# A change to a kernel

A Trainium2 kernel in raw Bass. Each change is traced through the code before it is run; then its result is given, and at the end why.

## The inputs

From the reference program:

~~~python
kernel_name = 'mk_prb_d1_jaxref_r4_2d08ed'
~~~

The reference program's inputs, by name, type and shape:

~~~text
L0_attn_x: float32 [4, 1024, 256]
L0_attn_conv_w: float32 [256, 1, 4]
L0_attn_conv_b: float32 [256]
L0_attn_Wd: float32 [256, 256]
L0_attn_bd: float32 [256]
L0_attn_Wb: float32 [16, 256]
L0_attn_Wc: float32 [16, 256]
L0_attn_log_a: float32 [256, 16]
L0_attn_Wg: float32 [256, 256]
L0_attn_bg: float32 [256]
L0_attn_Wo: float32 [256, 256]
L0_attn_bo: float32 [256]
L0_ffn_kernel: float32 [256, 256]
L0_ffn_bias: float32 [256]
L0_ffn_a: float32 [256, 16]
L0_ffn_b: float32 [16, 256]
~~~

## The kernel

This version passes the check below. Parts that the changes do not touch are left out, as marked.

~~~python
from contextlib import ExitStack
import concourse.bass as bass
from concourse import mybir
ALU = mybir.AluOpType
ACT = mybir.ActivationFunctionType
AX = mybir.AxisListType
F32 = mybir.dt.float32
BF16 = mybir.dt.bfloat16
RMAX = bass.bass_isa.ReduceOp.max
P = 128
Q = 32
ROUND = 12582912.0
SPLIT = 6144.0
QMAX = 7.0
EPS = 1e-5
TILES = 8
FRONT_SLOTS = {0: [("T", 0), ("T", 1), ("X", 0)], 1: [("V", 0)], 2: [("V", 1)], 5: [("Z", 0), ("Z", 1)]}
AHEAD = {"T": 2, "V": 2, "Z": 2, "X": 1}
SIDE_SLOTS = {0: [("G", 0)], 1: [("C", 1), ("G", 1)], 3: [("C", 2)], 4: [("E", 0)], 5: [("C", 3)],
              7: [("C", 4), ("E", 1)]}
def build_layer(nc, x, conv_w, conv_b, Wd, bd, Wb, Wc, log_a, Wg, bg, Wo, bo, kern, bias, a, b_, out):
    NB, L, D = x.shape
    STATE = Wb.shape[0]
    TAPS = conv_w.shape[2]
    RANK = a.shape[1]
    PAD = TAPS - 1
    HALVES = D // P
    NQ = P // Q
    BLOCKS = HALVES * NQ
    QUADS = STATE // NQ
    CH = 512
    ROW_CHUNKS = L // CH
    NC = NB * ROW_CHUNKS
    TT = CH // P
    SEG = CH + 1
    RING = 5
    XRING = 4
    PARTS = 3
    BCR = 2 * STATE
    OUTS = TT // 2
    assert HALVES == 2 and QUADS * HALVES == TILES and BCR == 32 and ROW_CHUNKS == 2
    front_uses = [("T", 0, h) for h in range(HALVES)] + [("V", 0, h) for h in range(HALVES)]
    front_uses += [("T", 1, 0), ("T", 1, 1), ("Z", 0, 0), ("Z", 0, 1), ("X", 0, 0), ("V", 1, 0), ("V", 1, 1)]
    front_uses += [("Z", 1, 0), ("Z", 1, 1)]
    side_uses = [("ab", 0, 0), ("C", 0, 0)]
    for c in range(NC):
        for slot in range(TILES):
            front_uses += [(kind, c + AHEAD[kind], i) for kind, i in FRONT_SLOTS.get(slot, [])
                           if c + AHEAD[kind] < NC]
            for kind, i in SIDE_SLOTS.get(slot, []):
                if kind == "C" and 4 * c + i < 4 * NC:
                    side_uses.append(("C", c + i // 4, i % 4))
                elif kind in "GE" and c > 0:
                    side_uses.append((kind, c - 1, i))
    side_uses += [("G", NC - 1, 0), ("G", NC - 1, 1), ("E", NC - 1, 0), ("E", NC - 1, 1)]
    def front_use(kind, c, i):
        return divmod(front_uses.index((kind, c, i)), 2)[::-1]
    def side_use(kind, c, i):
        return divmod(side_uses.index((kind, c, i)), 2)[::-1]
    with ExitStack() as ctx:
        def sb(name, shape, dt=F32):
            return ctx.enter_context(nc.sbuf_tensor(name, shape, dt))
        def pb(name, shape, dt=F32):
            return ctx.enter_context(nc.psum_tensor(name, shape, dt))
        def sem(name):
            return ctx.enter_context(nc.semaphore(name))
        dt_rep = sb("dt_rep", [P, 2, BLOCKS, CH])
        u_rep = sb("u_rep", [P, 2, BLOCKS, CH])
        bc_parts = sb("bc_parts", [PARTS * BCR, 2, CH], BF16)
        c_sb = sb("c_sb", [P, QUADS, CH])
        xnT = sb("xnT", [P, XRING, HALVES, PAD + CH])
        decay = sb("decay", [P, 2, NQ, SEG])
        hbuf = sb("hbuf", [P, RING, NQ, SEG])
        h_state = sb("h_state", [P, QUADS, HALVES, NQ])
        yg = sb("yg", [P, HALVES, CH])
        xin = sb("xin", [P, 2, TT, D])
        xh = sb("xh", [P, HALVES, CH])
        xc = sb("xc", [P, 2, HALVES, CH])
# ... lines 79 to 84 left out
        WoT = sb("WoT", [P, HALVES, D])
        Wff = sb("Wff", [P, HALVES, D])
        WbcT = sb("WbcT", [P, HALVES, PARTS, BCR])
        taps = sb("taps", [P, HALVES * TAPS, P])
# ... lines 89 to 92 left out
        ones = sb("ones", [P, P], BF16)
        a_col = sb("a_col", [P, BLOCKS, QUADS])
        bd_col = sb("bd_col", [P, HALVES])
        bg_col = sb("bg_col", [P, HALVES])
# ... lines 97 to 112 left out
        kern_nat = room[:, 1536:2048]
        quant = room[:, 2048:2560]
        q_hi = room[:, 2560:3072]
        q_lo = room[:, 3072:3584]
# ... lines 117 to 121 left out
        aT = room2[0:RANK, 768:768 + D]
        la_nat = room2[:, 1024:1024 + BLOCKS * STATE].rearrange("p (k n) -> p k n", k=BLOCKS)
        pick_f = room2[0:PARTS * BCR, 1152:1152 + BCR]
        brow = room2[:, 1280:1536]
# ... lines 126 to 129 left out
        b_rest2 = room2[:, 2304:2560]
        spread_q = room2[:, 2560:2560 + NQ * P].rearrange("p (q n d) -> p q n d", q=NQ, n=NQ)
        y_ps = pb("y_ps", [P, HALVES, CH])
        b_ps = pb("b_ps", [P, 2, CH])
        side = pb("side", [P, 2, CH])
        front = pb("front", [P, 2, CH])
        cols_loaded = sem("cols_loaded")
# ... lines 137 to 153 left out
        taps_made = sem("taps_made")
        picks_made = sem("picks_made")
        bias_made = sem("bias_made")
        u0_filled = sem("u0_filled")
# ... lines 158 to 167 left out
        xc_ready = sem("xc_ready")
# ... lines 169 to 179 left out
        side_filled = [sem(f"side_filled{i}") for i in range(2)]
        side_drained = [sem(f"side_drained{i}") for i in range(2)]
# ... lines 182 to 191 left out
        SPREAD = 16 * NQ * NQ
        COLS = 4
        W_DMAS = 12
# ... lines 195 to 197 left out
        def wait_filled(eng, sems, use):
            bank, n = use
            eng.wait_ge(sems[bank], n + 1)
        def wait_free(eng, sems, use):
            bank, n = use
            if n > 0:
                eng.wait_ge(sems[bank], n)
        block = ctx.enter_context(nc.Block())
        @block.sync
        def _(sp):
            def load_x(c):
                if c >= 2:
                    wait_filled(sp, front_filled, front_use("T", c - 2, 1))
                sp.dma_start(xin[:, c % 2], x_chunk[c]).then_inc(x_loaded[c % 2], 16)
            def to_states(made, rep, c, done):
                for q in range(NQ):
                    for n4 in range(NQ):
                        dst = rep[Q * n4:Q * n4 + Q, c % 2, q:q + NQ + 1:NQ]
                        sp.dma_start(dst, made[Q * q:Q * q + Q]).then_inc(done, 16)
            def spread_dt(c):
                sp.wait_ge(dt_ready, HALVES * (c + 1))
                if c > 1:
                    sp.wait_ge(decay_ready, TILES * (c - 1))
                to_states(sp_lin, dt_rep, c, dt_spread)
            def spread_u(c):
                sp.wait_ge(u_ready, HALVES * (c + 1))
                if c > 1:
                    sp.wait_ge(inp_ready, TILES * (c - 1))
                to_states(sp_log, u_rep, c, u_spread)
            def load_res(c, j):
                if c > 0:
                    sp.wait_ge(out_stored[j], 16 * c)
                sp.dma_start(xres[:, j], x_pair[OUTS * c + j]).then_inc(xres_loaded[j], 16)
            def store(c, j):
                bank, n = side_use("E", c, j)
                sp.wait_ge(side_drained[bank], n + 1)
                sp.dma_start(out_pair[OUTS * c + j], xres[:, j]).then_inc(out_stored[j], 16)
            load_x(0)
# ... lines 236 to 247 left out
            for nat, w in ((wg_nat, Wg), (wo_nat, Wo)):
                sp.dma_start(nat, w.rearrange("(h p) d -> p h d", p=P)).then_inc(w_loaded, 16)
            for n4 in range(NQ):
                sp.dma_start(la_nat[Q * n4:Q * n4 + Q],
                             log_a.rearrange("(k p) n -> p k n", p=Q)).then_inc(w_loaded, 16)
# ... lines 253 to 280 left out
        def _(pool):
# ... lines 282 to 288 left out
            def inv_std(c):
                pool.wait_ge(ln_stats, c + 1)
                if c > 0:
                    pool.wait_ge(xn_ready, c)
                nc.gpsimd.tensor_tensor(rstd[:], var_eps[:], minus_half[:], ALU.pow).then_inc(rstd_ready, 1)
                pool.wait_ge(rstd_ready, c + 1)
                nc.gpsimd.tensor_tensor(nmr[:], neg_mean[:], rstd[:], ALU.mult).then_inc(nmr_ready, 1)
            def delta_of(c):
                for h in range(HALVES):
                    pool.wait_ge(sp_ready, HALVES * c + h + 1)
                    nc.gpsimd.tensor_tensor(sp_lin[:, h], sp_lin[:, h], sp_log[:, h],
                                            ALU.add).then_inc(dt_ready, 1)
            def u_of(c):
                for h in range(HALVES):
                    pool.wait_ge(dt_ready, HALVES * c + h + 1)
                    nc.gpsimd.tensor_tensor(sp_log[:, h], sp_lin[:, h], xc[:, c % 2, h],
                                            ALU.mult).then_inc(u_ready, 1)
            def times_c(c, i):
                t = TILES * c + i
                m, h = divmod(i, HALVES)
                if h == 0:
                    bank, n = side_use("C", c, m)
                    pool.wait_ge(side_drained[bank], n + 1)
                if c % ROW_CHUNKS < ROW_CHUNKS - 1:
                    pool.wait_ge(h_ready, TILES * (c // ROW_CHUNKS) + i + 1)
                else:
                    pool.wait_ge(scanned, t + 1)
                steps = hbuf[:, t % RING, :, 1:SEG]
                nc.gpsimd.tensor_tensor(steps, steps, c_sb[:, m].unsqueeze(1).broadcast_to([P, NQ, CH]),
                                        ALU.mult).then_inc(prod_ready, 1)
            inv_std(0)
            pool.wait_ge(absmax_own, 1)
            nc.gpsimd.partition_all_reduce(mx[:, 3:4], mx[:, 2:3], P, RMAX).then_inc(absmax_all, 1)
            inv_std(1)
            inv_std(2)
            for c in range(NC):
                for i in range(TILES):
                    if i == 2 and c + 3 < NC:
                        inv_std(c + 3)
                    if c == 0 and i == 1:
                        delta_of(1)
                    if i == 7 and c + 2 < NC:
                        delta_of(c + 2)
                    if i == (0 if c > 0 else 2) and c + 1 < NC:
                        u_of(c + 1)
                    if TILES * c + i + 1 < TILES * NC:
                        times_c(c, i)
        @block.scalar
        def _(act):
            def norm(c):
                act.wait_ge(nmr_ready, c + 1)
                for tt in range(TT):
                    ins = nc.scalar.activation(xin[:, c % 2, tt], xin[:, c % 2, tt], ACT.Identity,
                                               bias=nmr[:, tt:tt + 1], scale=rstd[:, tt:tt + 1])
                ins.then_inc(xn_ready, 1)
            def evict_T(c, h):
                use = front_use("T", c, h)
                wait_filled(act, front_filled, use)
                if h == 0 and c >= XRING:
                    wait_filled(act, side_filled, side_use("E", c - XRING, OUTS - 1))
                nc.scalar.copy(xnT[:, c % XRING, h, PAD:PAD + CH], front[:, use[0]]).then_inc(
                    front_drained[use[0]], 1)
            def pad(c):
                ahead = xnT[:, c % XRING, :, 0:PAD]
                if c % ROW_CHUNKS == 0:
                    nc.scalar.memzero(ahead).then_inc(pad_ready, 1)
                else:
                    nc.scalar.copy(ahead, xnT[:, (c - 1) % XRING, :, CH:CH + PAD]).then_inc(pad_ready, 1)
            def conv_act(c, h):
                use = front_use("V", c, h)
                if c >= 2 and h == 0:
                    act.wait_ge(u_ready, HALVES * (c - 1))
                    wait_filled(act, front_filled, front_use("X", c - 2, 0))
                if c >= 1:
                    act.wait_ge(xc_ready, HALVES * (c - 1) + h + 1)
                wait_filled(act, front_filled, use)
                nc.scalar.activation(xh[:, h], front[:, use[0]], ACT.Identity, bias=cb_col[:, h:h + 1])
                nc.scalar.activation(xc[:, c % 2, h], front[:, use[0]], ACT.Tanh,
                                     bias=cb_col[:, h:h + 1]).then_inc(front_drained[use[0]], 1)
            def softplus_exp(c, h):
                if c > 0 and h == 0:
                    act.wait_ge(dt_spread, SPREAD * c)
                if c > 1 and h == 0:
                    act.wait_ge(u_spread, SPREAD * (c - 1))
                if c == 1 and h == 0:
                    act.wait_ge(u0_filled, BLOCKS)
                use = front_use("Z", c, h)
                wait_filled(act, front_filled, use)
                nc.scalar.activation(sp_log[:, h], front[:, use[0]], ACT.Abs,
                                     bias=bd_col[:, h:h + 1]).then_inc(sp_abs, 1)
                nc.scalar.activation(sp_lin[:, h], front[:, use[0]], ACT.Relu,
                                     bias=bd_col[:, h:h + 1]).then_inc(front_drained[use[0]], 1)
                act.wait_ge(sp_abs, HALVES * c + h + 1)
                nc.scalar.activation(sp_log[:, h], sp_log[:, h], ACT.Exp, scale=-1.0).then_inc(sp_exp, 1)
            def softplus_log(c):
                for h in range(HALVES):
                    act.wait_ge(sp_exp, HALVES * c + h + 1)
                    nc.scalar.activation(sp_log[:, h], sp_log[:, h], ACT.Ln, bias=1.0).then_inc(sp_ready, 1)
            def bc_high(c):
                use = front_use("X", c, 0)
                if c >= 2:
                    wait_filled(act, side_filled, side_use("C", c - 2, QUADS - 1))
                wait_filled(act, front_filled, use)
                nc.scalar.copy(bc_parts[:, c % 2], front[0:PARTS * BCR, use[0]]).then_inc(bc_hi, 1)
            def make_decay(c, i):
                t = TILES * c + i
                m, h = divmod(i, HALVES)
                if i == 0:
                    act.wait_ge(dt_spread, SPREAD * (c + 1))
                if t >= 2:
                    act.wait_ge(scanned, t - 1)
                for q in range(NQ):
                    k = NQ * h + q
                    ins = nc.scalar.activation(decay[:, i % 2, q, 1:SEG], dt_rep[:, c % 2, k], ACT.Exp,
                                               scale=a_col[:, k, m:m + 1])
                ins.then_inc(decay_ready, 1)
            def copy_c(c, m):
                use = side_use("C", c, m)
                if c > 0:
                    act.wait_ge(prod_ready, TILES * (c - 1) + HALVES * (m + 1))
                wait_filled(act, side_filled, use)
                nc.scalar.copy(c_sb[:, m], side[:, use[0]]).then_inc(side_drained[use[0]], 1)
            def gate(c, h):
                use = side_use("G", c, h)
                wait_filled(act, side_filled, use)
                nc.scalar.activation(yg[:, h], side[:, use[0]], ACT.Tanh, scale=0.5,
                                     bias=bg_col[:, h:h + 1]).then_inc(side_drained[use[0]], 1)
            def drain_out(c, j):
                use = side_use("E", c, j)
                wait_filled(act, side_filled, use)
                nc.scalar.copy(xres[:, j].rearrange("p t d -> p (t d)"), side[:, use[0]]).then_inc(
                    side_drained[use[0]], 1)
            pad(0)
            norm(0)
            for h in range(HALVES):
                evict_T(0, h)
            norm(1)
            act.wait_ge(wd_transposed, 1)
            nc.scalar.copy(WdT[:].rearrange("p h d -> p (h d)"), y_ps[:, 0]).then_inc(w_evicted, 1)
            act.wait_ge(cols_halved, 1)
            act.wait_ge(w_loaded, 16 * W_DMAS)
            for n4 in range(NQ):
                src = la_nat[Q * n4:Q * n4 + Q].rearrange("p k (m n) -> p k m n", n=NQ)[:, :, :, n4]
                ins = nc.scalar.activation(a_col[Q * n4:Q * n4 + Q], src, ACT.Exp)
            ins.then_inc(a_exp, 1)
            for h in range(HALVES):
                conv_act(0, h)
            for h in range(HALVES):
                evict_T(1, h)
            pad(1)
            act.wait_ge(w_transposed, 1)
            nc.scalar.copy(WgT[:].rearrange("p h d -> p (h d)"), y_ps[:, 1]).then_inc(w_evicted, 1)
            nc.scalar.mul(WoT[:].rearrange("p h d -> p (h d)"), b_ps[:, 0], 0.5).then_inc(w_evicted, 1)
            for h in range(HALVES):
                softplus_exp(0, h)
            softplus_log(0)
            bc_high(0)
            conv_act(1, 0)
            for k in range(0, BLOCKS, 2):
                act.wait_ge(u0_filled, k + 1)
                nc.scalar.copy(u_rep[:, 0, k], y_ps[:, 0]).then_inc(u0_copied[0], 1)
            copy_c(0, 0)
            act.wait_ge(a_ready, 1)
            act.wait_ge(pool_memsets, 2)
            make_decay(0, 0)
            conv_act(1, 1)
            norm(2)
            for h in range(HALVES):
                softplus_exp(1, h)
            for c in range(NC):
                for i in range(TILES):
                    if i + 1 < TILES:
                        make_decay(c, i + 1)
                    if i == 0 and c > 1:
                        drain_out(c - 2, 1)
                    if i == 5 and c > 0:
                        drain_out(c - 1, 0)
                    if i in (2, 3) and c + 2 < NC:
                        conv_act(c + 2, i - 2)
                    for kind, m in SIDE_SLOTS.get(i, []):
                        if kind == "G" and c > 0:
                            gate(c - 1, m)
                        if kind == "C" and QUADS * c + m < QUADS * NC:
                            copy_c(c + m // QUADS, m % QUADS)
                    if i == 0 and c == 0:
                        softplus_log(1)
                    if i == 0 and c + 2 < NC:
                        for h in range(HALVES):
                            evict_T(c + 2, h)
                        pad(c + 2)
                    if i == 1 and c + 1 < NC:
                        bc_high(c + 1)
                    if i == 4 and c + 3 < NC:
                        norm(c + 3)
                    if i in (5, 6) and c + 2 < NC:
                        softplus_exp(c + 2, i - 5)
                    if i == 7 and c + 2 < NC:
                        softplus_log(c + 2)
                    if i + 1 == TILES and c + 1 < NC:
                        make_decay(c + 1, 0)
            drain_out(NC - 2, 1)
            for h in range(HALVES):
                gate(NC - 1, h)
            for j in range(OUTS):
                drain_out(NC - 1, j)
        @block.vector
        def _(dve):
            chain = [0]
            def link(ins):
                chain[0] += 1
                ins.then_inc(dve_chain, 1)
                dve.wait_ge(dve_chain, chain[0])
            def norm_stats(c):
                dve.wait_ge(x_loaded[c % 2], 16 * (c // 2 + 1))
                if c > 0:
                    dve.wait_ge(nmr_ready, c)
                for tt in range(TT):
                    ins = nc.vector.bn_stats(stats[:, tt], xin[:, c % 2, tt])
                ins.then_inc(ln_link, 1)
                dve.wait_ge(ln_link, 2 * c + 1)
                for tt in range(TT):
                    ins = nc.vector.bn_aggr(mv[:, tt], stats[:, tt])
                ins.then_inc(ln_link, 1)
                dve.wait_ge(ln_link, 2 * c + 2)
                nc.vector.tensor_scalar(var_eps[:], mv[:, :, 1], EPS, None, ALU.add)
                nc.vector.tensor_scalar(neg_mean[:], mv[:, :, 0], -1.0, None, ALU.mult).then_inc(ln_stats, 1)
            def silu(c, h):
                bank, n = front_use("V", c, h)
                dve.wait_ge(front_drained[bank], n + 1)
                nc.vector.scalar_tensor_tensor(out=xc[:, c % 2, h], in0=xc[:, c % 2, h], scalar=1.0,
                                               in1=xh[:, h], op0=ALU.add, op1=ALU.mult).then_inc(xc_ready, 1)
            def bc_split(c):
                bank, n = front_use("X", c, 0)
                dve.wait_ge(bc_hi, c + 1)
                nc.vector.tensor_tensor(bc_rest[:], front[0:2 * BCR, bank], bc_parts[0:2 * BCR, c % 2],
                                        ALU.subtract).then_inc(front_drained[bank], 1)
                dve.wait_ge(front_drained[bank], n + 1)
                nc.vector.tensor_copy(bc_parts[0:2 * BCR, c % 2], bc_rest[:]).then_inc(bc_mid, 1)
                dve.wait_ge(bc_mid, c + 1)
                nc.vector.tensor_tensor(bc_parts[0:BCR, c % 2], bc_rest[0:BCR], bc_parts[0:BCR, c % 2],
                                        ALU.subtract).then_inc(bc_ready, 1)
            def times_b(c, i):
                t = TILES * c + i
                m, h = divmod(i, HALVES)
                if i == 0 and c > 0:
                    dve.wait_ge(u_spread, SPREAD * c)
                if i < HALVES and c == 0:
                    for copied in u0_copied:
                        dve.wait_ge(copied, NQ // 2 * (i + 1))
                if h == 0:
                    dve.wait_ge(b_filled, QUADS * c + m + 1)
                if t >= RING:
                    dve.wait_ge(summed, t - RING + 1)
                tile = hbuf[:, t % RING]
                if c % ROW_CHUNKS == 0:
                    nc.vector.memset(tile[:, :, 0:1], 0.0)
                else:
                    nc.vector.tensor_copy(tile[:, :, 0], h_state[:, m, h])
                nc.vector.tensor_tensor(tile[:, :, 1:SEG], u_rep[:, c % 2, NQ * h:NQ * h + NQ],
                                        b_ps[:, m % 2].unsqueeze(1).broadcast_to([P, NQ, CH]),
                                        ALU.mult).then_inc(inp_ready, 1)
            def scan(c, i):
                t = TILES * c + i
                dve.wait_ge(inp_ready, t + 1)
                dve.wait_ge(decay_ready, t + 1)
                tile = hbuf[:, t % RING].rearrange("p s l -> p (s l)")
                nc.vector.tensor_tensor_scan(tile, decay[:, i % 2].rearrange("p s l -> p (s l)"), tile, 0.0,
                                             ALU.mult, ALU.add).then_inc(scanned, 1)
            def keep_state(c, i):
                t = TILES * c + i
                m, h = divmod(i, HALVES)
                dve.wait_ge(scanned, TILES * c + i + 1)
                nc.vector.tensor_copy(h_state[:, m, h], hbuf[:, t % RING, :, CH]).then_inc(h_ready, 1)
            def last_product():
                i = TILES - 1
                t = TILES * (NC - 1) + i
                bank, n = side_use("C", NC - 1, QUADS - 1)
                dve.wait_ge(side_drained[bank], n + 1)
                dve.wait_ge(scanned, t + 1)
                steps = hbuf[:, t % RING, :, 1:SEG]
                nc.vector.tensor_tensor(steps, steps, c_sb[:, QUADS - 1].unsqueeze(1).broadcast_to([P, NQ, CH]),
                                        ALU.mult).then_inc(last_prod_ready, 1)
            def gate_y(c, h):
                bank, n = side_use("G", c, h)
                dve.wait_ge(side_drained[bank], n + 1)
                dve.wait_ge(summed, TILES * (c + 1) - HALVES + h + 1)
                nc.vector.scalar_tensor_tensor(out=yg[:, h], in0=yg[:, h], scalar=1.0, in1=y_ps[:, h],
                                               op0=ALU.add, op1=ALU.mult).then_inc(y_gated, 1)
            nc.vector.memset(ones[:], 1.0)
            nc.vector.memset(bias_parts[:], 0.0)
# ... lines 579 to 592 left out
            nc.vector.scalar_tensor_tensor(out=mx[:, 2:3], in0=mx[:, 1:2], scalar=-1.0, in1=mx[:, 0:1],
                                           op0=ALU.mult, op1=ALU.max).then_inc(absmax_own, 1)
            link(nc.vector.tensor_tensor(pick_f, ident[0:96, 0:32], ident[0:96, 32:64], ALU.add))
            link(nc.vector.tensor_tensor(pick_f, pick_f, ident[0:96, 64:96], ALU.add))
            nc.vector.tensor_copy(pick[:], pick_f.unsqueeze(2).broadcast_to([PARTS * BCR, BCR, Q]))
            nc.vector.tensor_copy(spread_q, ident[:].rearrange("p (q d) -> p q d", q=NQ).unsqueeze(2)
                                  .broadcast_to([P, NQ, NQ, Q]))
            link(nc.vector.tensor_tensor(sum_n4[:], ident[:, 0:Q], ident[:, Q:2 * Q], ALU.add))
            link(nc.vector.tensor_tensor(sum_n4[:], sum_n4[:], ident[:, 2 * Q:3 * Q], ALU.add))
            nc.vector.tensor_tensor(sum_n4[:], sum_n4[:], ident[:, 3 * Q:4 * Q], ALU.add).then_inc(picks_made, 1)
            dve.wait_ge(absmax_all, 1)
            s0, s_neg, s_lo, s_res, s_q, s_inv, ns_hi, ns_lo = (scale[:, i:i + 1] for i in range(8))
# ... lines 605 to 607 left out
            link(nc.vector.scalar_tensor_tensor(out=s_res, in0=scale_hi[:], scalar=-QMAX, in1=mx[:, 3:4],
                                                op0=ALU.mult, op1=ALU.add))
            link(nc.vector.scalar_tensor_tensor(out=s_res, in0=s_lo, scalar=-QMAX, in1=s_res,
                                                op0=ALU.mult, op1=ALU.add))
            link(nc.vector.scalar_tensor_tensor(out=s_q, in0=s_res, scalar=1.0 / QMAX, in1=s0,
                                                op0=ALU.mult, op1=ALU.add))
            link(nc.vector.reciprocal(s_inv, s_q))
            link(nc.vector.tensor_copy(scale_hi[:], s_q))
            link(nc.vector.tensor_tensor(ns_lo, scale_hi[:], s_q, ALU.subtract))
            link(nc.vector.tensor_scalar(ns_hi, scale_hi[:], -1.0, None, ALU.mult))
            link(nc.vector.tensor_scalar(s_neg, s_q, -1.0, None, ALU.mult))
            link(nc.vector.tensor_scalar(quant, kern_nat, s_inv, None, ALU.mult))
            link(nc.vector.tensor_scalar(q_hi, quant, SPLIT, None, ALU.add))
            link(nc.vector.tensor_scalar(q_hi, q_hi, -SPLIT, None, ALU.add))
            link(nc.vector.tensor_tensor(q_lo, quant, q_hi, ALU.subtract))
            link(nc.vector.scalar_tensor_tensor(out=q_res, in0=q_hi, scalar=ns_hi, in1=kern_nat,
                                                op0=ALU.mult, op1=ALU.add))
            link(nc.vector.scalar_tensor_tensor(out=q_res, in0=q_hi, scalar=ns_lo, in1=q_res,
                                                op0=ALU.mult, op1=ALU.add))
            link(nc.vector.scalar_tensor_tensor(out=q_res, in0=q_lo, scalar=s_neg, in1=q_res,
                                                op0=ALU.mult, op1=ALU.add))
            link(nc.vector.scalar_tensor_tensor(out=quant, in0=q_res, scalar=s_inv, in1=quant,
                                                op0=ALU.mult, op1=ALU.add))
            link(nc.vector.tensor_scalar(quant, quant, ROUND, None, ALU.add))
            link(nc.vector.tensor_scalar(quant, quant, -ROUND, -QMAX - 1.0, ALU.add, ALU.max))
            link(nc.vector.tensor_scalar(quant, quant, QMAX, s_q, ALU.min, ALU.mult))
            for h in range(HALVES):
                silu(0, h)
            dve.wait_ge(bca_transposed, 1)
            for part in range(PARTS):
                ins = nc.vector.tensor_copy(WbcT[:, :, part],
                                            b_ps[:, 1, 0:HALVES * BCR].rearrange("p (h r) -> p h r", h=HALVES))
            ins.then_inc(wbc_evicted, 1)
            nc.vector.tensor_copy(aT, b_ps[0:RANK, 1, 128:128 + D]).then_inc(aT_evicted, 1)
            dve.wait_ge(a_exp, 1)
            nc.vector.tensor_scalar(a_col[:], a_col[:], -1.0, None, ALU.mult).then_inc(a_ready, 1)
            use = side_use("ab", 0, 0)
            wait_filled(dve, side_filled, use)
            nc.vector.tensor_tensor(Wff[:].rearrange("p h d -> p (h d)"), quant, side[:, use[0]],
                                    ALU.add).then_inc(side_drained[use[0]], 1)
            dve.wait_ge(w_loaded, 16 * W_DMAS)
            link(nc.vector.tensor_tensor(brow, brow, brow2, ALU.add))
            link(nc.vector.tensor_copy(b_hi, brow))
            link(nc.vector.tensor_tensor(b_rest, brow, b_hi, ALU.subtract))
            link(nc.vector.tensor_copy(b_mid, b_rest))
            link(nc.vector.tensor_tensor(b_rest2, b_rest, b_mid, ALU.subtract))
            for part, src in enumerate((b_hi, b_mid, b_rest2)):
                r = slice(32 * part, 32 * part + 1)
                ins = nc.vector.tensor_copy(bias_parts[r], src[r].unsqueeze(1).broadcast_to([1, 2, D]))
            ins.then_inc(bias_made, 1)
            norm_stats(2)
            for h in range(HALVES):
                dve.wait_ge(sp_ready, h + 1)
                nc.vector.tensor_tensor(sp_lin[:, h], sp_lin[:, h], sp_log[:, h], ALU.add).then_inc(dt_ready, 1)
            for h in range(HALVES):
                dve.wait_ge(dt_ready, h + 1)
                nc.vector.tensor_tensor(sp_log[:, h], sp_lin[:, h], xc[:, 0, h], ALU.mult).then_inc(u_ready, 1)
            bc_split(0)
            silu(1, 0)
            for k in range(1, BLOCKS, 2):
                dve.wait_ge(u0_filled, k + 1)
                nc.vector.tensor_copy(u_rep[:, 0, k], y_ps[:, 1]).then_inc(u0_copied[1], 1)
            times_b(0, 0)
            silu(1, 1)
            for c in range(NC):
                keeps = c % ROW_CHUNKS < ROW_CHUNKS - 1
                for i in range(TILES):
                    scan(c, i)
                    if i + 1 < TILES:
                        times_b(c, i + 1)
                    if keeps:
                        keep_state(c, i)
                    if c > 0 and i == 2:
                        for h in range(HALVES):
                            gate_y(c - 1, h)
                    if i == 0 and c + 3 < NC:
                        norm_stats(c + 3)
                    if i == 1 and c + 1 < NC:
                        bc_split(c + 1)
                    if i in (2, 3) and c + 2 < NC:
                        silu(c + 2, i - 2)
                    if i + 1 == TILES and c + 1 < NC:
                        times_b(c + 1, 0)
            last_product()
            for h in range(HALVES):
                gate_y(NC - 1, h)
        @block.tensor
        def _(pe):
            def transposes(c):
                pe.wait_ge(xn_ready, c + 1)
                for h in range(HALVES):
                    use = front_use("T", c, h)
                    wait_free(pe, front_drained, use)
                    for tt in range(TT):
                        ins = nc.tensor.transpose(front[:, use[0], tt * P:(tt + 1) * P],
                                                  xin[:, c % 2, tt, h * P:(h + 1) * P], ident[:])
                    ins.then_inc(front_filled[use[0]], 1)
            def conv(c, h):
                use = front_use("V", c, h)
                wait_free(pe, front_drained, use)
                pe.wait_ge(pad_ready, c + 1)
                for j in range(TAPS):
                    ins = nc.tensor.matmul(front[:, use[0]], taps[:, h * TAPS + j],
                                           xnT[:, c % XRING, h, j:j + CH], start=(j == 0), stop=(j == TAPS - 1))
                ins.then_inc(front_filled[use[0]], 1)
            def delta(c, e):
                use = front_use("Z", c, e)
                pe.wait_ge(xc_ready, HALVES * (c + 1))
                wait_free(pe, front_drained, use)
                for h in range(HALVES):
                    ins = nc.tensor.matmul(front[:, use[0]], WdT[:, h, e * P:(e + 1) * P], xc[:, c % 2, h],
                                           start=(h == 0), stop=(h == HALVES - 1))
                ins.then_inc(front_filled[use[0]], 1)
            def proj_bc(c):
                use = front_use("X", c, 0)
                wait_free(pe, front_drained, use)
                for h in range(HALVES):
                    ins = nc.tensor.matmul(front[0:PARTS * BCR, use[0]], WbcT[:, h].rearrange("p a r -> p (a r)"),
                                           xc[:, c % 2, h], start=(h == 0), stop=(h == HALVES - 1))
                ins.then_inc(front_filled[use[0]], 1)
            def fill_b(c, m):
                if m == 0:
                    pe.wait_ge(bc_ready, c + 1)
                if QUADS * c + m >= 2:
                    pe.wait_ge(inp_ready, TILES * c + HALVES * (m - 1))
                nc.tensor.matmul(b_ps[:, m % 2], pick[:, NQ * m:NQ * m + NQ].rearrange("r a q -> r (a q)"),
                                 bc_parts[:, c % 2], start=True, stop=True).then_inc(b_filled, 1)
            def fill_c(c, m):
                use = side_use("C", c, m)
                wait_free(pe, side_drained, use)
                row = STATE + NQ * m
                nc.tensor.matmul(side[:, use[0]], pick[:, row:row + NQ].rearrange("r a q -> r (a q)"),
                                 bc_parts[:, c % 2], start=True, stop=True).then_inc(side_filled[use[0]], 1)
            def sum_states(c, i):
                t = TILES * c + i
# ... lines 743 to 745 left out
                if c == 0 and m == 0:
                    pe.wait_ge(u0_copied[h], BLOCKS // 2)
                if t + 1 < TILES * NC:
                    pe.wait_ge(prod_ready, t + 1)
                else:
                    pe.wait_ge(last_prod_ready, 1)
                for q in range(NQ):
                    ins = nc.tensor.matmul(y_ps[Q * q:Q * q + Q, h], sum_n4[:], hbuf[:, t % RING, q, 1:SEG],
                                           start=(m == 0), stop=(m == QUADS - 1))
                ins.then_inc(summed, 1)
            def gate(c, e):
                use = side_use("G", c, e)
                wait_free(pe, side_drained, use)
                for h in range(HALVES):
                    ins = nc.tensor.matmul(side[:, use[0]], WgT[:, h, e * P:(e + 1) * P],
                                           xnT[:, c % XRING, h, PAD:PAD + CH],
                                           start=(h == 0), stop=(h == HALVES - 1))
                ins.then_inc(side_filled[use[0]], 1)
            def out_product_x(c, j):
                use = side_use("E", c, j)
                wait_free(pe, side_drained, use)
                nc.tensor.matmul(side[:, use[0]], ones[:], bias_parts[:].rearrange("p t d -> p (t d)"),
                                 start=True, stop=False)
                for tt in range(2):
                    tok = (2 * j + tt) * P
                    for h in range(HALVES):
                        nc.tensor.matmul(side[:, use[0], tt * D:(tt + 1) * D],
                                         xnT[:, c % XRING, h, PAD + tok:PAD + tok + P], Wff[:, h],
                                         start=False, stop=False)
                pe.wait_ge(xres_loaded[j], 16 * (c + 1))
                nc.tensor.matmul(side[:, use[0]], ident[:], xres[:, j].rearrange("p t d -> p (t d)"),
                                 start=False, stop=False)
            def out_product_y(c, j):
                use = side_use("E", c, j)
                pe.wait_ge(y_gated, HALVES * (c + 1))
                for tt in range(2):
                    tok = (2 * j + tt) * P
                    for h in range(HALVES):
                        ins = nc.tensor.matmul(side[:, use[0], tt * D:(tt + 1) * D], yg[:, h, tok:tok + P],
                                               WoT[:, h], start=False, stop=(tt == 1 and h == HALVES - 1))
                ins.then_inc(side_filled[use[0]], 1)
            def transpose_w(dst, nat):
                for h in range(HALVES):
                    for e in range(HALVES):
                        ins = nc.tensor.transpose(dst[:, h * D + e * P:h * D + (e + 1) * P],
                                                  nat[:, e, h * P:(h + 1) * P], ident[:])
                return ins
# ... lines 793 to 804 left out
            for h in range(HALVES):
                ins = nc.tensor.transpose(b_ps[0:RANK, 1, 128 + h * P:128 + (h + 1) * P], a_nat[:, h], ident[:])
            ins.then_inc(bca_transposed, 1)
            transpose_w(y_ps[:, 1], wg_nat)
            transpose_w(b_ps[:, 0], wo_nat).then_inc(w_transposed, 1)
            pe.wait_ge(w_evicted, 1)
            for e in range(HALVES):
                delta(0, e)
            pe.wait_ge(wbc_evicted, 1)
            proj_bc(0)
            pe.wait_ge(aT_evicted, 1)
            use = side_use("ab", 0, 0)
            for h in range(HALVES):
                ins = nc.tensor.matmul(side[:, use[0], h * D:(h + 1) * D], aT[:, h * P:(h + 1) * P], b_nat,
                                       start=True, stop=True)
            ins.then_inc(side_filled[use[0]], 1)
            conv(1, 0)
            pe.wait_ge(w_evicted, 3)
            for k in range(BLOCKS):
                h, q = divmod(k, NQ)
                pe.wait_ge(u_ready, h + 1)
                if k == 0:
                    pe.wait_ge(picks_made, 1)
                if k >= 2:
                    pe.wait_ge(u0_copied[k % 2], k // 2)
                nc.tensor.matmul(y_ps[:, k % 2], spread_q[:, q].rearrange("p n d -> p (n d)"),
                                 sp_log[:, h], start=True, stop=True).then_inc(u0_filled, 1)
            fill_b(0, 0)
            fill_c(0, 0)
            conv(1, 1)
            for e in range(HALVES):
                delta(1, e)
            for c in range(NC):
                for i in range(TILES):
                    t = TILES * c + i
                    if i % HALVES == 0 and t + 2 < TILES * NC:
                        m = i // HALVES + 1
                        fill_b(c + m // QUADS, m % QUADS)
                    for kind, m in SIDE_SLOTS.get(i, []):
                        if kind == "C" and QUADS * c + m < QUADS * NC:
                            fill_c(c + m // QUADS, m % QUADS)
                        if kind == "G" and c > 0:
                            gate(c - 1, m)
                    if t >= 3:
                        sum_states((t - 3) // TILES, (t - 3) % TILES)
                    for kind, k in FRONT_SLOTS.get(i, []):
                        if kind == "Z" and c + 2 < NC:
                            delta(c + 2, k)
                        if kind == "T" and k == 0 and c + 2 < NC:
                            transposes(c + 2)
                        if kind == "X" and c + 1 < NC:
                            proj_bc(c + 1)
                        if kind == "V" and c + 2 < NC:
                            conv(c + 2, k)
                    for kind, j in SIDE_SLOTS.get(i, []):
                        if kind == "E" and c > 0:
                            if c == 1 and j == 0:
                                pe.wait_ge(bias_made, 1)
                            out_product_x(c - 1, j)
                            out_product_y(c - 1, j)
            for e in range(HALVES):
                gate(NC - 1, e)
            for j in range(OUTS):
                out_product_x(NC - 1, j)
            for i in range(TILES - 3, TILES):
                sum_states(NC - 1, i)
            for j in range(OUTS):
                out_product_y(NC - 1, j)
_INS = ['L0_attn_x', 'L0_attn_conv_w', 'L0_attn_conv_b', 'L0_attn_Wd', 'L0_attn_bd', 'L0_attn_Wb', 'L0_attn_Wc',
        'L0_attn_log_a', 'L0_attn_Wg', 'L0_attn_bg', 'L0_attn_Wo', 'L0_attn_bo', 'L0_ffn_kernel', 'L0_ffn_bias',
        'L0_ffn_a', 'L0_ffn_b']
def kernel(**inputs):
    import numpy as _np
# ... lines 878 to 882 left out
    for name in _INS:
        v = _np.ascontiguousarray(inputs[name])
        arrays[f"in_{name}_dram"] = v
        args.append(nc.dram_tensor(f"in_{name}_dram", v.shape, _mybir.dt.from_np(v.dtype), kind="ExternalInput").ap())
    shape = inputs['L0_attn_x'].shape
    args.append(nc.dram_tensor("out_0_dram", shape, _mybir.dt.float32, kind="ExternalOutput").ap())
# ... lines 889 to 892 left out
~~~

## The check

Each version is built for the chip and then run in the instruction-level simulator with its race detector on. The run must end, and the outputs must be finite and agree with the reference within bounds. A version can fail by a data race, a semaphore race, a deadlock, NaN or inf, wrong values, a read of memory that it has not written, or a refusal by the build. The simulator fills memory that was never written with NaN and refuses most reads of bytes that still belong to an earlier tile. The race detector takes semaphore waits and drains, with what follows from them, as order. Queue order serves between TensorE's matmuls and transposes, except in the row-tile case below; on another engine it does not order a compute instruction's write after an earlier compute instruction's read, whatever the distance. It also counts as data races, when nothing orders them, two engines on one PSUM bank and 32-partition quadrant, reads included; two matmuls from different row tiles of one tiling mode into one bank and quadrant; and two Pool instructions in which different Q7 cores both read or both write the same 16 partitions, the cores being counted from each operand's start partition. A wait on an engine's compute instruction covers its earlier compute instructions. Most reads of SBUF or PSUM bytes last written under another tensor's name are refused, padding included.

## Change 1, to the kernel above

~~~diff
--- before.py
+++ after.py
@@ -41,12 +41,13 @@
     assert HALVES == 2 and QUADS * HALVES == TILES and BCR == 32 and ROW_CHUNKS == 2
     front_uses = [("T", 0, h) for h in range(HALVES)] + [("V", 0, h) for h in range(HALVES)]
     front_uses += [("T", 1, 0), ("T", 1, 1), ("Z", 0, 0), ("Z", 0, 1), ("X", 0, 0), ("V", 1, 0), ("V", 1, 1)]
-    front_uses += [("Z", 1, 0), ("Z", 1, 1)]
     side_uses = [("ab", 0, 0), ("C", 0, 0)]
     for c in range(NC):
         for slot in range(TILES):
             front_uses += [(kind, c + AHEAD[kind], i) for kind, i in FRONT_SLOTS.get(slot, [])
                            if c + AHEAD[kind] < NC]
+            if c == 0 and slot == 0:
+                front_uses += [("Z", 1, 0), ("Z", 1, 1)]
             for kind, i in SIDE_SLOTS.get(slot, []):
                 if kind == "C" and 4 * c + i < 4 * NC:
                     side_uses.append(("C", c + i // 4, i % 4))
@@ -325,11 +326,11 @@
                 for i in range(TILES):
                     if i == 2 and c + 3 < NC:
                         inv_std(c + 3)
-                    if c == 0 and i == 1:
+                    if c == 0 and i == 3:
                         delta_of(1)
                     if i == 7 and c + 2 < NC:
                         delta_of(c + 2)
-                    if i == (0 if c > 0 else 2) and c + 1 < NC:
+                    if i == (0 if c > 0 else 4) and c + 1 < NC:
                         u_of(c + 1)
                     if TILES * c + i + 1 < TILES * NC:
                         times_c(c, i)
@@ -443,18 +444,19 @@
                 softplus_exp(0, h)
             softplus_log(0)
             bc_high(0)
-            conv_act(1, 0)
-            for k in range(0, BLOCKS, 2):
+            def copy_u0(k):
                 act.wait_ge(u0_filled, k + 1)
                 nc.scalar.copy(u_rep[:, 0, k], y_ps[:, 0]).then_inc(u0_copied[0], 1)
+            copy_u0(0)
+            copy_u0(2)
+            conv_act(1, 0)
             copy_c(0, 0)
+            copy_u0(4)
+            copy_u0(6)
+            norm(2)
             act.wait_ge(a_ready, 1)
             act.wait_ge(pool_memsets, 2)
             make_decay(0, 0)
-            conv_act(1, 1)
-            norm(2)
-            for h in range(HALVES):
-                softplus_exp(1, h)
             for c in range(NC):
                 for i in range(TILES):
                     if i + 1 < TILES:
@@ -471,6 +473,11 @@
                         if kind == "C" and QUADS * c + m < QUADS * NC:
                             copy_c(c + m // QUADS, m % QUADS)
                     if i == 0 and c == 0:
+                        conv_act(1, 1)
+                    if i == 1 and c == 0:
+                        for h in range(HALVES):
+                            softplus_exp(1, h)
+                    if i == 2 and c == 0:
                         softplus_log(1)
                     if i == 0 and c + 2 < NC:
                         for h in range(HALVES):
@@ -641,10 +648,6 @@
             nc.vector.tensor_copy(aT, b_ps[0:RANK, 1, 128:128 + D]).then_inc(aT_evicted, 1)
             dve.wait_ge(a_exp, 1)
             nc.vector.tensor_scalar(a_col[:], a_col[:], -1.0, None, ALU.mult).then_inc(a_ready, 1)
-            use = side_use("ab", 0, 0)
-            wait_filled(dve, side_filled, use)
-            nc.vector.tensor_tensor(Wff[:].rearrange("p h d -> p (h d)"), quant, side[:, use[0]],
-                                    ALU.add).then_inc(side_drained[use[0]], 1)
             dve.wait_ge(w_loaded, 16 * W_DMAS)
             link(nc.vector.tensor_tensor(brow, brow, brow2, ALU.add))
             link(nc.vector.tensor_copy(b_hi, brow))
@@ -656,6 +659,10 @@
                 ins = nc.vector.tensor_copy(bias_parts[r], src[r].unsqueeze(1).broadcast_to([1, 2, D]))
             ins.then_inc(bias_made, 1)
             norm_stats(2)
+            use = side_use("ab", 0, 0)
+            wait_filled(dve, side_filled, use)
+            nc.vector.tensor_tensor(Wff[:].rearrange("p h d -> p (h d)"), quant, side[:, use[0]],
+                                    ALU.add).then_inc(side_drained[use[0]], 1)
             for h in range(HALVES):
                 dve.wait_ge(sp_ready, h + 1)
                 nc.vector.tensor_tensor(sp_lin[:, h], sp_lin[:, h], sp_log[:, h], ALU.add).then_inc(dt_ready, 1)
@@ -663,12 +670,15 @@
                 dve.wait_ge(dt_ready, h + 1)
                 nc.vector.tensor_tensor(sp_log[:, h], sp_lin[:, h], xc[:, 0, h], ALU.mult).then_inc(u_ready, 1)
             bc_split(0)
-            silu(1, 0)
-            for k in range(1, BLOCKS, 2):
+            def copy_u0(k):
                 dve.wait_ge(u0_filled, k + 1)
                 nc.vector.tensor_copy(u_rep[:, 0, k], y_ps[:, 1]).then_inc(u0_copied[1], 1)
+            copy_u0(1)
+            copy_u0(3)
             times_b(0, 0)
-            silu(1, 1)
+            silu(1, 0)
+            copy_u0(5)
+            copy_u0(7)
             for c in range(NC):
                 keeps = c % ROW_CHUNKS < ROW_CHUNKS - 1
                 for i in range(TILES):
@@ -680,6 +690,8 @@
                     if c > 0 and i == 2:
                         for h in range(HALVES):
                             gate_y(c - 1, h)
+                    if i == 0 and c == 0:
+                        silu(1, 1)
                     if i == 0 and c + 3 < NC:
                         norm_stats(c + 3)
                     if i == 1 and c + 1 < NC:
@@ -820,20 +832,18 @@
             ins.then_inc(side_filled[use[0]], 1)
             conv(1, 0)
             pe.wait_ge(w_evicted, 3)
+            pe.wait_ge(picks_made, 1)
             for k in range(BLOCKS):
                 h, q = divmod(k, NQ)
                 pe.wait_ge(u_ready, h + 1)
-                if k == 0:
-                    pe.wait_ge(picks_made, 1)
                 if k >= 2:
                     pe.wait_ge(u0_copied[k % 2], k // 2)
                 nc.tensor.matmul(y_ps[:, k % 2], spread_q[:, q].rearrange("p n d -> p (n d)"),
                                  sp_log[:, h], start=True, stop=True).then_inc(u0_filled, 1)
-            fill_b(0, 0)
-            fill_c(0, 0)
+                if k == NQ - 1:
+                    fill_b(0, 0)
+                    fill_c(0, 0)
             conv(1, 1)
-            for e in range(HALVES):
-                delta(1, e)
             for c in range(NC):
                 for i in range(TILES):
                     t = TILES * c + i
@@ -856,6 +866,9 @@
                             proj_bc(c + 1)
                         if kind == "V" and c + 2 < NC:
                             conv(c + 2, k)
+                    if t == 0:
+                        for e in range(HALVES):
+                            delta(1, e)
                     for kind, j in SIDE_SLOTS.get(i, []):
                         if kind == "E" and c > 0:
                             if c == 1 and j == 0:
~~~

### Trace

1. The hunks in order.
- Use list: `("Z",1,0)`, `("Z",1,1)` move from before the loop to after the slot 0 entries of c=0. This renumbers the `front` banks 0/1 and the `front_filled`/`front_drained` counts.
- Pool: `delta_of(1)` moves to i=3 and `u_of(1)` to i=4. These touch `sp_lin`, `sp_log` and `xc`.
- ACT prologue: the u0 copies are split around `conv_act(1, 0)` and `copy_c(0, 0)`. `conv_act(1,1)` and `softplus_exp(1,h)` leave it, and `norm(2)` moves earlier.
- ACT loop, c=0: `conv_act(1,1)` at i=0, both `softplus_exp(1,h)` at i=1, `softplus_log(1)` at i=2.
- DVE: the `Wff` add moves after `norm_stats(2)` (side bank 0).
- DVE: the u0 copies are split around `times_b(0, 0)` and `silu(1, 0)`.
- DVE loop: `silu(1, 1)` moves to c=0, i=0, after `scan`, `times_b(0,1)` and `keep_state`.
- PE prologue: the `picks_made` wait is hoisted, `fill_b(0,0)` and `fill_c(0,0)` move to k=3, and `delta(1,e)` is removed.
- PE loop: `delta(1,e)` is issued at t=0, after `proj_bc(1)`.

2. Numbering of `front`. Eleven entries precede the loop: T00 0, T01 1, V00 2, V01 3, T10 4, T11 5, Z00 6, Z01 7, X00 8, V10 9, V11 10. Then come T20 11, T21 12, X10 13, Z10 14, Z11 15, V20 16, V21 17. The bank is index mod 2 and n is index div 2. T20 is bank 1 n=5, T21 bank 0 n=6, X10 bank 1 n=6, Z10 bank 0 n=7, Z11 bank 1 n=7. PE at t=0 issues `transposes(2)`, `proj_bc(1)`, `delta(1,0)`, `delta(1,1)`, then V20 at i=1. List and PE issue order agree.

3. Does the interleaved u0 chain progress? QUADS is 4 and BLOCKS is 8.
- PE k=2 needs `u0_copied[0]` ≥ 1, from ACT `copy_u0(0)`. PE k=3 needs `u0_copied[1]` ≥ 1, from DVE `copy_u0(1)`, issued after `bc_split(0)`.
- `fill_b(0,0)` then needs `bc_ready` ≥ 1, given by `bc_split(0)`. `fill_c(0,0)` is side index 1, bank 1 n=0, so it has no wait.
- k=4 and k=5 need counts of 2, from `copy_u0(2)` and `copy_u0(3)`.
- k=6 needs `u0_copied[0]` ≥ 3. ACT first passes `conv_act(1,0)` (filled by `conv(1,0)`) and `copy_c(0,0)` (filled at k=3), then copies block 4.
- k=7 needs `u0_copied[1]` ≥ 3. DVE first passes `times_b(0,0)`, which needs both counts ≥ 2 and `b_filled` ≥ 1, then `silu(1,0)`, then block 5.
The prologue therefore completes.

4. `Wff` after the move. `fill_c(0,0)` uses side bank 1 while the `ab` product is in side bank 0, so the later drain blocks nothing there. The next bank 0 use is C01, index 2, n=1. `wait_free` asks `side_drained[0]` ≥ 1, which is the `Wff` add itself. This closes.

5. `xc` chunk 1. `proj_bc` reads `xc[:, c % 2, h]` and holds no wait on `xc_ready`. Previously `delta(1,e)` ran earlier on PE with `pe.wait_ge(xc_ready, HALVES * (c + 1))`, that is ≥ 4, and covered it. That wait now comes after `proj_bc(1)`. Is there another path from the silu writes?
- `silu(1,0)` precedes DVE `copy_u0(5)`, the third increment of `u0_copied[1]`, which PE awaits at k=7. Half 0 is ordered.
- `silu(1,1)` writes `xc[:, 1, 1]` inside the DVE loop at i=0. PE waits between k=7 and `proj_bc(1)` are: `front_drained[0]` ≥ 5 (X00) and `pad_ready` for `conv(1,1)`; `xn_ready` ≥ 3 (ACT `norm(2)`, through Pool from `norm_stats(2)`, before `silu`); `front_drained[1]` ≥ 5 (ACT, V10); `front_drained[0]` ≥ 6 (ACT, V11); `front_drained[1]` ≥ 6 (ACT, `evict_T(2,0)`).

6. Could the ACT increments carry `silu(1,1)` indirectly? ACT runs `make_decay(0,1)`, `conv_act(1,1)`, then `evict_T(2,0)`. The decay has t=1, so it takes no `scanned` wait. `conv_act(1,1)` waits `xc_ready` ≥ 2, the chunk 0 silus. `evict_T(2,0)` waits only for its fill. None carries `xc_ready` = 4. The tanh write of `xc[:,1,1]` is covered, but the in-place silu write is not.
In the other direction, `silu(1,1)` waits `front_drained[0]` ≥ 6, set by `conv_act(1,1)`, which owes nothing to PE's X10 matmul. PE's second `proj_bc(1)` matmul and DVE's write to the same bytes are unordered. The Trainium skill states that engines are independent and synchronise only through semaphores. This is a data race.

7. Do both sides run? PE has all its waits as above. DVE has `scan(0,0)` with `decay_ready` ≥ 1, and `times_b(0,1)` with both `u0_copied` at 4, since ACT block 6 and DVE block 7 are done. `keep_state(0,0)` waits on its own scan. Then `silu(1,1)` runs. Both accesses occur. DVE has a scan over 4*513 columns and a product ahead of the silu, so the matmul may well read tanh values.

8. Does the rest finish? `delta(1,0)` needs `xc_ready` ≥ 4 and `front_drained[0]` ≥ 7 (`evict_T(2,1)`), and both come. `delta(1,1)` needs `front_drained[1]` ≥ 7. The seventh bank 1 drain is X10, by `bc_split(1)`, which waits `bc_hi` ≥ 2 from `bc_high(1)`.
On ACT at i=1, `copy_c(0,1)` and `softplus_exp(1,1)` both precede `bc_high(1)`. `softplus_exp(1,1)` waits for Z11 to be filled, which is `delta(1,1)`. `copy_c(0,1)` waits for `fill_c(0,1)`, which PE issues only at i=1, behind `delta(1,1)`. PE waits for DVE, DVE for ACT and ACT for PE. This is a deadlock on every schedule, if the run gets that far.

9. Pool. `delta_of(1)` before `times_c(0,3)` needs `sp_ready` from `softplus_log(1)` at ACT i=2. `u_of(1)` follows at i=4 and needs that sum. Neither adds a fault before the cycle in step 8. Part of `sum_states` is left out, but it starts at t=3, beyond the cycle.

10. Two faults are certain. The unordered pair of step 6, `proj_bc(1)` against `silu(1,1)`, executes before PE sticks: `delta(1,1)` sits behind `proj_bc(1)`, and `delta(1,0)` ahead of it needs `xc_ready` = 4, so the silu has already run. With the race detector on, the race should be met first. The deadlock of step 8 is next, and would be the report if races were only listed after a finished run. The forecast is a data race.

Verdict before the run: it fails with a data race (chance of passing: 2 in 100).

### Result

The version failed with a data race.

~~~text
RaceCondition: Single-core race (core 0)
WRITE(xc) without proper synchronization with prior op READ(xc) which is PE instruction #77, but this WRITE is only synchronized with PE instructions through #66.
Prior Instruction I-2460 :  PE Matmult out=[dt.float32@front_set+512:[[1024, 96], [1, 512]]] in=[dt.float32@xc_set+1536:[[2048, 128], [1, 512]], dt.float32@WbcT_set+96:[[192, 128], [1, 96]]] start_tensor_calc=False stop_tensor_calc=True tile_size=(128, 128) tile_position=(0, 0)  update:S[front_filled1]++1
Current Instruction I-1677 : DVE TensorScalarPtr wait:S[front_drained0]>=6 out=[dt.float32@xc_set+1536:[[2048, 128], [1, 512]]] in=[dt.float32@xc_set+1536:[[2048, 128], [1, 512]], 1, dt.float32@xh_set+512:[[1024, 128], [1, 512]]] op0=AluOpType.add reverse0=False op1=AluOpType.mult reverse1=False apply_transpose=False is_tensor_scalar_addr=False is_scalar_tensor_tensor=True is_tensor_tensor_scan=False negate_second_output=False  update:S[xc_ready]++1
~~~

## Trying a fix

Steps 5 and 6 found the race: matmul #77 is the half 1 read of `proj_bc(1)`, and the write is `silu(1, 1)`. The repair issues `delta(1, e)`, with its wait for `xc_ready` of 4, before `proj_bc(1)`. Step 8's cycle needs `softplus_exp(1, h)` ahead of `copy_c(0, 1)`.

~~~diff
--- before.py
+++ after.py
@@ -48,5 +48,5 @@
                            if c + AHEAD[kind] < NC]
             if c == 0 and slot == 0:
-                front_uses += [("Z", 1, 0), ("Z", 1, 1)]
+                front_uses[-1:-1] = [("Z", 1, 0), ("Z", 1, 1)]
             for kind, i in SIDE_SLOTS.get(slot, []):
                 if kind == "C" and 4 * c + i < 4 * NC:
@@ -468,4 +468,7 @@
                     if i in (2, 3) and c + 2 < NC:
                         conv_act(c + 2, i - 2)
+                    if i == 1 and c == 0:
+                        for h in range(HALVES):
+                            softplus_exp(1, h)
                     for kind, m in SIDE_SLOTS.get(i, []):
                         if kind == "G" and c > 0:
@@ -475,7 +478,4 @@
                     if i == 0 and c == 0:
                         conv_act(1, 1)
-                    if i == 1 and c == 0:
-                        for h in range(HALVES):
-                            softplus_exp(1, h)
                     if i == 2 and c == 0:
                         softplus_log(1)
@@ -864,10 +864,10 @@
                             transposes(c + 2)
                         if kind == "X" and c + 1 < NC:
+                            if c == 0:
+                                for e in range(HALVES):
+                                    delta(1, e)
                             proj_bc(c + 1)
                         if kind == "V" and c + 2 < NC:
                             conv(c + 2, k)
-                    if t == 0:
-                        for e in range(HALVES):
-                            delta(1, e)
                     for kind, j in SIDE_SLOTS.get(i, []):
                         if kind == "E" and c > 0:
~~~

The order becomes T20, T21, Z10, Z11, X10 in both list and PE. `delta(1, 0)` waits for all chunk 1 silus; the two deltas need only the `evict_T(2, h)` drains. `proj_bc(1)` needs `front_drained[1]` of 7, given by `softplus_exp(1, 0)`, now ahead of `copy_c(0, 1)`. The risk is the left-out order on the sync queue: were `spread_dt(1)` ahead of `load_x(3)`, the later `delta_of(1)` would deadlock behind `inv_std(3)`. A pass is likely. Chance of passing: 80 in 100.

The patched version passed the check.

The pass confirms that the new order of uses closes and that the left-out sync queue order does no harm in the check. The patched version was not run on a chip. The patch cures the fault. It gives up `proj_bc(1)` ahead of `delta(1, e)` and `copy_c(0, 1)` ahead of `softplus_exp(1, h)`. The move on ACT does not by itself answer step 8's cycle, since `softplus_exp(1, 1)` would still wait behind the X10 drain; the new order of uses breaks that one. The move answers a cycle that the new order would make: `proj_bc(1)` waits for the Z10 drain, which would otherwise come after `copy_c(0, 1)`, and that waits for `fill_c(0, 1)` behind `proj_bc(1)` on PE. Neither move was tested alone, so this division rests on the code.

## Why change 1 failed

The rule comes from the check text: queue order on PE does not order a later DVE write after a PE read, nor a PE read after a DVE write. A semaphore path has to do it.

Before the change, the prologue's `delta(1, e)` ran `pe.wait_ge(xc_ready, HALVES * (c + 1))` ahead of `proj_bc(1)`, which has no such wait of its own. A chip would be harmed: engines synchronise only through semaphores, so the B/C projection can take tanh values in place of silu values (not run).

The trace in hindsight. The forecast was right. Steps 5 and 6 decided it: they listed PE's waits before `proj_bc(1)` and showed that none carries `xc_ready` = 4.

The result settles step 10's doubt over which fault is met first. It also bears out step 7's early read, since the message has the read as the prior operation.

Step 8's deadlock follows from the code but was not run. The patched version lacks it: Z10 becomes index 13 and Z11 index 14, so for a free bank they wait for the T20 and T21 drains, besides `xc_ready` = 4. X10 becomes index 15 and waits for the Z10 drain, which ACT now gives before `copy_c(0, 1)`.

To carry over. When a block that holds a semaphore wait is moved later on its engine, check each instruction it used to precede for reads or writes that relied on that wait, especially where the producer also moves later.
